# A change to a kernel

A Trainium2 kernel in raw Bass. Each change is traced through the code before it is run; then its result is given, and at the end why.

## The inputs

From the reference program:

~~~python
kernel_name = 'mk_gnn_preln_d1_gnn_r32_4bff94'
_drawn_inputs = setup_inputs
def setup_inputs(seed: int=0):
    np.random.seed(seed)
    _w = jnp.asarray
    def _rec_inputs():
        import jax
        import jax.numpy as jnp
        _gk = jax.random.key(seed)
        x = -1.686e-05 + 1 * jax.random.normal(jax.random.fold_in(_gk, 1), (3125, 160), jnp.float32)
        _s = jax.random.randint(jax.random.fold_in(_gk, 2), (25000,), 0, 3125, jnp.int32)
        _d = jax.random.randint(jax.random.fold_in(_gk, 3), (25000,), 0, 3125, jnp.int32)
        _loop = jnp.arange(3125, dtype=jnp.int32)
        src = jnp.concatenate([_s, _d, _loop])
        dst = jnp.concatenate([_d, _s, _loop])
        _o = jnp.argsort(dst, stable=True)
        src = src[_o]
        dst = dst[_o]
        edge_attr_4 = -0.000107899 + 1.00008 * jax.random.normal(jax.random.fold_in(_gk, 11), (53125, 4), jnp.float32)
        edge_attr_8 = jax.random.uniform(jax.random.fold_in(_gk, 12), (53125, 8), jnp.float32, 0.0, 1)
        return (x, src, dst, edge_attr_4, edge_attr_8)
    x, src, dst, edge_attr_4, edge_attr_8 = _rec_inputs()
    def _L0_gnn_setup():
        import jax, jax.numpy as jnp
        import numpy as np
        N = 50000
        E = 25000
        MUL0 = 64
        MUL1 = 32
        NB = 8
        HID = 64
        WNUM = MUL0 + MUL0 + MUL1 + MUL1
        D_IN = MUL0 + 3 * MUL1
        AVG_DEG = E / N
        key = jax.random.key(seed)
        ks = jax.random.split(key, 16)
        p = lambda i, s: jax.random.normal(ks[i], s, jnp.float32)
        return {'node_features': p(0, (N, D_IN)), 'edge_sh': p(1, (E, 4)), 'edge_embed': jax.random.uniform(ks[2], (E, NB), jnp.float32), 'W1_s': p(3, (MUL0, MUL0)), 'W1_v': p(4, (MUL1, MUL1)), 'fc_w1': p(5, (NB, HID)), 'fc_b1': jnp.zeros((HID,), jnp.float32), 'fc_w2': p(6, (HID, WNUM)) * 0.1, 'fc_b2': jnp.zeros((WNUM,), jnp.float32), 'W2_s': p(7, (96, 96)), 'W2_v': p(8, (96, MUL1)), 'Wsc_s': p(9, (MUL0, 96)), 'Wsc_v': p(10, (MUL1, MUL1)), 'edge_index': jax.random.randint(ks[11], (2, E), 0, N)}
    _L0_gnn_all = _L0_gnn_setup()
    _L0_gnn_in = {k: v for k, v in _L0_gnn_all.items() if k in ('W1_s', 'W1_v', 'fc_w1', 'fc_b1', 'fc_w2', 'fc_b2', 'W2_s', 'W2_v', 'Wsc_s', 'Wsc_v')}
    del _L0_gnn_all
    return {'x': x, 'src': src, 'dst': dst, 'edge_attr_4': edge_attr_4, 'edge_attr_8': edge_attr_8, 'L0_gnn_W1_s': _L0_gnn_in['W1_s'], 'L0_gnn_W1_v': _L0_gnn_in['W1_v'], 'L0_gnn_fc_w1': _L0_gnn_in['fc_w1'], 'L0_gnn_fc_b1': _L0_gnn_in['fc_b1'], 'L0_gnn_fc_w2': _L0_gnn_in['fc_w2'], 'L0_gnn_fc_b2': _L0_gnn_in['fc_b2'], 'L0_gnn_W2_s': _L0_gnn_in['W2_s'], 'L0_gnn_W2_v': _L0_gnn_in['W2_v'], 'L0_gnn_Wsc_s': _L0_gnn_in['Wsc_s'], 'L0_gnn_Wsc_v': _L0_gnn_in['Wsc_v']}
def setup_inputs(seed=0):
    import zlib
    import numpy as np
    out = dict(_drawn_inputs(seed))
    spreads = {'L0_gnn_fc_b1': (0.0, 0.1), 'L0_gnn_fc_b2': (0.0, 0.1)}
    factors = {}
    for name, (base, spread) in spreads.items():
        noise = np.random.default_rng([zlib.crc32(name.encode()), seed]).standard_normal(out[name].shape)
        drawn = base * np.exp(spread * noise) if base else spread * noise
        out[name] = jnp.asarray(drawn.astype(out[name].dtype))
    for name, factor in factors.items():
        out[name] = (out[name] * factor).astype(out[name].dtype)
    return out
~~~

## The kernel

This version passes the check below. Parts that the changes do not touch are left out, as marked.

~~~python
from contextlib import ExitStack
import concourse.bass as bass
from concourse import mybir
F32 = mybir.dt.float32
I32 = mybir.dt.int32
ALU = mybir.AluOpType
ACT = mybir.ActivationFunctionType
AX = mybir.AxisListType
N = 3125
E = 53125
D = 160
S0, V0, NC = 64, 32, 3
VD = V0 * NC
NB, HID, WN = 8, 64, 192
TE = 128
QT = 4
NQ = -(-E // (TE * QT))
NT = NQ * QT
EP = NT * TE
SLOTS = 4
NI = NQ // SLOTS
WIN = 16
AC = 4
NTN = 125
NN = N // NTN
WIDE = 112
G = 5
NG = NN // G
LEAD = 3
EPS = 1e-5
ZEROS, ZERO_DMA, ZERO_POOL = 2048, 6144, 9300
WARM_NODES = 17
PC = 320
assert NI * SLOTS == NQ and NN * NTN == N and NG * G == NN and NI - LEAD == NN - 2
def build(nc, x, src_t, dst_t, dst_q, sh_t, emb_t, w1s, w1v, fc1, fb1, fc2, fb2, w2s, w2v, wscs, wscv, out):
    ctx = ExitStack()
    with ctx:
        def sb(name, shape, dt=F32):
            return ctx.enter_context(nc.sbuf_tensor(name, shape, dt))
        def sem(name):
            return ctx.enter_context(nc.semaphore(name))
# ... lines 42 to 49 left out
        w_s = sb("w_s", [VD, S0 + 96])
# ... lines 51 to 53 left out
        fb1_sb = sb("fb1_sb", [2 * HID, 1])
        fc2_sb = sb("fc2_sb", [2 * HID, WN])
        fb2_sb = sb("fb2_sb", [128, WN])
        hid = sb("hid", [128, 2, 2, TE])
        src_sb = sb("src_sb", [128, NT], I32)
# ... lines 59 to 61 left out
        M = sb("M", [128, QT, WIN])
        S = sb("S", [128, 2, QT, WIN, 4])
        base = sb("base", [1, NT])
        base_i = sb("base_i", [1, NT], I32)
        widest_i = sb("widest_i", [1, 1], I32)
        agg = sb("agg", [128, (N + WIN) * AC])
        ps = ctx.enter_context(nc.psum_tensor("ps", [128, 8, 512], F32))
        table = nc.dram_tensor("table", [N, D], F32, kind="Internal").ap()
        dmin_d = nc.dram_tensor("dmin_d", [NQ, QT], F32, kind="Internal").ap()
        spread_d = nc.dram_tensor("spread_d", [NQ, QT], F32, kind="Internal").ap()
        agg_v = agg[:, 0:N * AC].rearrange("p (n c) -> p n c", c=AC)
        xv = x.rearrange("(t p) d -> p t d", p=NTN)
        tablev = table.rearrange("(t p) d -> p t d", p=NTN)
        def vec(ap):
            return ap.rearrange("p (m c) -> p c m", c=NC)
        tmp = ctx.enter_context(ExitStack())
        def sbt(name, shape, dt=F32):
            return tmp.enter_context(nc.sbuf_tensor(name, shape, dt))
        ident = sbt("ident", [128, 128])
        zero = sbt("zero", [128, 1])
        zeros = sbt("zeros", [128, ZEROS])
        eps = sbt("eps", [NTN, 1])
        root = sbt("root", [NTN, 1])
        prod = sbt("prod", [NTN, NN, D])
        stats = sbt("stats", [NTN, NN, 6])
        meanvar = sbt("meanvar", [NTN, NN, 2])
        rstd = sbt("rstd", [NTN, NN])
        nmr = sbt("nmr", [NTN, NN])
        w_v_in = sbt("w_v_in", [VD, 2, V0])
        w_tab = sbt("w_tab", [VD, 128])
        own_c = sbt("own_c", [VD, NC])
        dst_sb = sbt("dst_sb", [128, NT], I32)
        minb = sbt("minb", [128, NT])
        dq = sbt("dq", [NQ, QT, TE], I32)
        dmin = sbt("dmin", [NQ, QT])
        dmax = sbt("dmax", [NQ, QT])
        spread = sbt("spread", [NQ, QT])
        qrow = sbt("qrow", [NQ, 1])
        early = sbt("early", [NQ, QT])
        spreadrow = sbt("spreadrow", [1, NT])
        widest = sbt("widest", [1, 1])
        s_x = [sem(f"s_x{g}") for g in range(NG)]
        s_idx, s_dq, s_wn, s_wo, s_oz = (sem("s_" + n) for n in ("idx", "dq", "wn", "wo", "oz"))
        s_pz, s_ident, s_iota, s_agg, s_zero, s_clear, s_cact = (
            sem("s_" + n) for n in ("pz", "ident", "iota", "agg", "zero", "clear", "cact"))
        s_stat, s_std, s_rstd, s_z, s_hT, s_hTsb = (sem("s_" + n) for n in ("stat", "std", "rstd", "z", "hT", "hTsb"))
        s_tstat = sem("s_tstat")
        s_prod, s_sb, s_tabw, s_own, s_scaled, s_dve = (
            sem("s_" + n) for n in ("prod", "sb", "tabw", "own", "scaled", "dve"))
        s_mm, s_mmout, s_mmb, s_spread = (sem("s_" + n) for n in ("mm", "mmout", "mmb", "spread"))
# ... lines 112 to 122 left out
        stores = [(0, 6, 3), (6, 12, 6), (12, 18, 9), (18, 22, 11), (22, NN, 13)]
        TABLE_IN = 32 * len(stores)
        def hT_ps(t):
            return ps[0:VD, t % 4, 0:2 * NTN].rearrange("p (a n) -> p a n", a=2)
        def prod_ps(t):
            return ps[0:NTN, 4 + (t // 2) % 4, 256 * (t % 2):256 * (t % 2) + S0 + 128]
        def pair_ps(k):
            return ps[0:NTN, 4 + k % 4, :].rearrange("p (t d) -> p t d", d=256)[:, :, 0:D]
        with nc.Block() as block:
            @block.sync
            def _(sp):
                for g in range(NG):
                    for lo, hi in ((0, WIDE), (WIDE, NTN)):
                        sp.dma_start(x_sb[lo:hi, g * G:g * G + G, :], xv[lo:hi, g * G:g * G + G, :]).then_inc(s_x[g], 16)
                sp.dma_start(dq[:, :, :], dst_q).then_inc(s_dq, 16)
                sp.dma_start(src_sb[:, :], src_t).then_inc(s_idx, 16)
                sp.dma_start(dst_sb[:, :], dst_t).then_inc(s_idx, 16)
                sp.dma_start(sh_sb[:, :, :], sh_t).then_inc(s_idx, 16)
                sp.wait_ge(s_agg, 1)
                for lo in range(0, ZERO_DMA, ZEROS):
                    sp.dma_start(agg[:, lo:lo + ZEROS], zeros[:, :]).then_inc(s_clear, 16)
                sp.wait_ge(s_oz, 1)
                for dst, w in other_loads:
                    sp.dma_start(dst, w).then_inc(s_wo, 16)
                for t0, t1, pairs in stores:
                    sp.wait_ge(s_sb, pairs)
                    for lo, hi in ((0, WIDE), (WIDE, NTN)):
                        sp.dma_start(tablev[lo:hi, t0:t1, :], prod[lo:hi, t0:t1, :]).then_inc(s_tabw, 16)
            @block.gpsimd
            def _(pool):
                nc.gpsimd.memset(ident[:, :], 0.0).then_inc(s_ident, 1)
                pool.wait_ge(s_ident, 1)
                nc.gpsimd.affine_select(out=ident[:, :], in_=ident[:, :], compare_op=ALU.not_equal, fill=1.0, base=0,
                                        pattern=[[-1, 128]], channel_multiplier=1).then_inc(s_ident, 1)
                nc.gpsimd.iota(qrow[:, :], pattern=[[0, 1]], base=0, channel_multiplier=NTN,
                               allow_small_or_imprecise_dtypes=True).then_inc(s_iota, 1)
                nc.gpsimd.memset(fc1_sb[:, :], 0.0)
                nc.gpsimd.memset(wo_s[:, :], 0.0).then_inc(s_oz, 1)
                nc.gpsimd.memset(dstrel[:, NT:], 0.0)
                nc.gpsimd.iota(iota[:, :], pattern=[[1, WIN]], base=0, channel_multiplier=0,
                               allow_small_or_imprecise_dtypes=True).then_inc(s_iota, 1)
                nc.gpsimd.memset(zeros[:, :], 0.0).then_inc(s_agg, 1)
                pool.wait_ge(s_mm, 1)
                nc.gpsimd.dma_start(dmin_d, dmin[:, :]).then_inc(s_mmout, 16)
                nc.gpsimd.dma_start(spread_d, spread[:, :]).then_inc(s_mmout, 16)
                pool.wait_ge(s_mmout, 32)
                flat = dmin_d.rearrange("q t -> (q t)").unsqueeze(0)
                nc.gpsimd.dma_start(minb[:, :], flat.broadcast_to([128, NT])).then_inc(s_mmb, 16)
                nc.gpsimd.dma_start(base[:, :], flat).then_inc(s_mmb, 16)
                nc.gpsimd.dma_start(spreadrow[:, :], spread_d.rearrange("q t -> (q t)").unsqueeze(0)).then_inc(
                    s_mmb, 16)
                pool.wait_ge(s_spread, 1)
                nc.gpsimd.memset(agg[:, ZERO_DMA:ZERO_POOL], 0.0).then_inc(s_agg, 1)
                pool.wait_ge(s_iota, 2)
                pool.wait_ge(s_agg, 2)
                pool.wait_ge(s_clear, 16 * (ZERO_DMA // ZEROS))
            @block.scalar
            def _(act):
                for dst, w in node_loads:
                    act.dma_start(dst, w).then_inc(s_wn, 16)
                act.wait_ge(s_zero, 2)
                nc.scalar.activation(root[:, :], eps[:, :], ACT.Sqrt)
                act.wait_ge(s_own, 2)
                act.wait_ge(s_wn, 16 * len(node_loads))
                nc.scalar.activation(w_s[0:S0, :], w_s[0:S0, :], ACT.Copy, scale=S0 ** -0.5)
                for comp in range(NC):
                    ins = nc.scalar.activation(w_tab[:, V0 * comp:V0 * (comp + 1)], w_v_in[:, 0, :], ACT.Copy,
                                               scale=own_c[:, comp:comp + 1])
                ins.then_inc(s_scaled, 1)
                def h_columns(t):
                    act.wait_ge(s_hT, t + 1)
                    nc.scalar.activation(hT[:, t, :, :], hT_ps(t), ACT.Relu).then_inc(s_hTsb, 1)
                def products(k):
                    t1 = min(2 * k + 2, NN)
                    act.wait_ge(s_prod, t1)
                    nc.scalar.copy(prod[:, 2 * k:t1, :], pair_ps(k)[:, 0:t1 - 2 * k, :]).then_inc(s_sb, 1)
                def clear(lo, hi):
                    nc.scalar.copy(agg[:, lo:hi], zero[:, 0:1].broadcast_to([128, hi - lo])).then_inc(s_cact, 1)
                def std(g):
                    act.wait_ge(s_stat, g + 1)
                    sl = slice(g * G, g * G + G)
                    nc.scalar.activation(rstd[:, sl], meanvar[:, sl, 1], ACT.Sqrt, bias=eps[:, 0:1]).then_inc(s_std, 1)
                std(0)
                for t in range(NN):
                    h_columns(t)
                    if t % G == 2 and t // G + 1 < NG:
                        std(t // G + 1)
                    if t % 2 == 1 and t >= 3:
                        products((t - 3) // 2)
                for k in range((NN - 3) // 2, (NN + 1) // 2):
                    products(k)
                clear(ZERO_POOL, (N + WIN) * AC)
                act.wait_ge(s_cact, 1)
            @block.vector
            def _(dve):
                chain = [0]
                def link(ins):
                    chain[0] += 1
                    ins.then_inc(s_dve, 1)
                    dve.wait_ge(s_dve, chain[0])
                def tile_stats(g):
# ... lines 224 to 242 left out
                def minima():
# ... lines 244 to 250 left out
                    link(nc.vector.tensor_scalar(early[:, :], early[:, :], float(NTN * (SLOTS * (LEAD - 1) - 2)), float(WIN),
                                                 ALU.is_gt, ALU.mult))
                    nc.vector.tensor_tensor(spread[:, :], spread[:, :], early[:, :], ALU.add).then_inc(s_mm, 1)
                def output_weights():
                    dve.wait_ge(s_wo, 16 * len(other_loads))
                    dve.wait_ge(s_wn, 16 * len(node_loads))
                    nc.vector.tensor_tensor(w_own[:, :, :], w_v_in[:, 1, :].unsqueeze(1).broadcast_to([VD, NC, V0]),
                                            own_c[:, :].unsqueeze(2).broadcast_to([VD, NC, V0]), ALU.mult)
                    for ap, k in ((wo_v[:, :], c), (wo_s[0:96, :], c), (wo_s[96:128, :], c * 3.0 ** -0.5)):
                        nc.vector.tensor_scalar_mul(ap, ap, k)
                def windows():
                    dve.wait_ge(s_idx, 48)
                    dve.wait_ge(s_mmb, 48)
                    link(nc.vector.scalar_tensor_tensor(dstrel[:, 0:NT], dst_sb[:, :], float(WIN), minb[:, :],
                                                        ALU.add, ALU.subtract))
                    nc.vector.tensor_scalar_add(base[:, :], base[:, :], -float(WIN))
                    link(nc.vector.tensor_reduce(widest[:, :], spreadrow[:, :], AX.X, ALU.max))
                    nc.vector.tensor_scalar_add(widest_i[:, :], widest[:, :], 1.0).then_inc(s_spread, 1)
                    dve.wait_ge(s_spread, 1)
                nc.vector.memset(zero[:, :], 0.0).then_inc(s_zero, 1)
                nc.vector.memset(eps[:, :], EPS).then_inc(s_zero, 1)
                nc.vector.memset(ps[64:96, 0:4, 0:2 * NTN], 0.0).then_inc(s_pz, 1)
                nc.vector.memset(w_s[S0:VD, :], 0.0)
                b, c = V0 ** -0.5, (2.0 / 96.0) ** 0.5
                nc.vector.memset(w_tab[:, V0 * NC:], 0.0).then_inc(s_own, 1)
                dve.wait_ge(s_ident, 2)
                link(nc.vector.tensor_reduce(own_c[:, :], ident[0:VD, 0:VD].rearrange("p (m c) -> p c m", c=NC),
# ... lines 278 to 292 left out
                    if g == 1:
                        minima()
                output_weights()
                windows()
            @block.tensor
            def _(pe):
                pe.wait_ge(s_ident, 2)
                for _ in range(WARM_NODES):
                    nc.tensor.matmul(ps[:, 7, 0:128], ident[:, :], ident[:, :], start=True, stop=True)
                pe.wait_ge(s_pz, 1)
                for t in range(NN + 2):
                    if t < NN:
                        pe.wait_ge(s_z, t + 1)
                        if t >= 4:
                            pe.wait_ge(s_hTsb, t - 3)
                        nc.tensor.transpose(hT_ps(t)[0:S0, 0, :], z_sb[:, t, 0:S0], ident[0:NTN, 0:NTN])
                        nc.tensor.transpose(hT_ps(t)[:, 1, :], z_sb[:, t, S0:D],
                                            ident[0:NTN, 0:NTN]).then_inc(s_hT, 1)
                    if t >= 2:
                        u = t - 2
                        if u == 0:
                            pe.wait_ge(s_scaled, 1)
                        pe.wait_ge(s_hTsb, u + 1)
                        if u >= 8:
                            pe.wait_ge(s_sb, u // 2 - 3)
                        nc.tensor.matmul(prod_ps(u)[:, 0:128], hT[:, u, 0, :], w_s[:, 0:128], start=True, stop=True)
                        nc.tensor.matmul(prod_ps(u)[:, S0:S0 + 128], hT[:, u, 1, :], w_tab[:, :],
                                         start=True, stop=True).then_inc(s_prod, 1)
        tmp.close()
        gath = sb("gath", [128, SLOTS, QT, D])
        P = sb("P", [128, 2, QT, PC])
        aggT = sb("aggT", [128, AC, NTN])
        hTt = sb("hTt", [VD, 2, NTN])
        gates = [sb(f"gates{k}", [NTN, V0]) for k in range(3)]
        xh = [sb(f"xh{k}", [NTN, D]) for k in range(3)]
        res = [sb(f"res{k}", [NTN, D]) for k in range(3)]
        p_emb = [sem(f"p_emb{u}") for u in range(SLOTS)]
        p_gath = [sem(f"p_gath{u}") for u in range(SLOTS)]
        p_last = [sem(f"p_last{j}") for j in range(QT)]
        p_hidps, p_hid, p_w, p_prod, p_S, p_out, p_agg, p_win = (
            sem("p_" + n) for n in ("hidps", "hid", "w", "prod", "S", "out", "agg", "win"))
        p_prime, p_seed, p_M = (sem("p_" + n) for n in ("prime", "seed", "M"))
        n_cols, n_ps, n_act, n_xh, n_gate, n_res, n_out = (
            sem("n_" + n) for n in ("cols", "ps", "act", "xh", "gate", "res", "out"))
        pass_sems = p_emb + p_gath + p_last + [p_prime, p_seed, p_M, p_hidps, p_hid, p_w, p_prod, p_S, p_out, p_agg, p_win,
                                      n_cols, n_ps, n_act, n_xh, n_gate, n_res, n_out]
        def hid_ps(g):
            return ps[:, g, 0:TE]
        hid_both = ps[:, 0:2, 0:TE]
        def w_ps(u):
            return ps[:, 2 + 2 * (u % 2):4 + 2 * (u % 2), :].rearrange("p b (j w) -> p (b j) w", j=2)
        def out_ps(q):
            bank = 0 if isinstance(q, int) and q == NQ - 2 else 6
            return ps[:, bank, 0:QT * WIN * AC].rearrange("p (j n c) -> p j n c", j=QT, c=AC)
# ... lines 347 to 350 left out
        def of(t):
            return 0 if not isinstance(t, int) or t < NN - 2 else t - (NN - 3)
        end = nc.values_load(widest_i[0:1, 0:1], min_val=1, max_val=N + WIN,
                             skip_runtime_bounds_check_because="dst lies in [0, N)")
        def passes():
            with nc.Block() as block:
                @block.sync
                def _(sp):
                    def step(i, u):
                        q = i * SLOTS + u
                        if not (isinstance(i, int) and i == 0):
                            sp.wait_ge(p_hidps, q - SLOTS + 1)
                        sp.dma_start(emb[:, u, :], emb_t[:, bass.ds(q * TE, TE)]).then_inc(p_emb[u], 16)
                    def store(t):
                        sp.wait_ge(n_res, t + 1)
                        sp.dma_start(out[bass.ds(t * NTN, NTN), :], res[of(t)][:, :]).then_inc(n_out, 16)
                    for i in range(LEAD + 1):
                        for u in range(SLOTS):
                            step(i, u)
                    with sp.Fori(LEAD + 1, NI) as i:
                        for u in range(SLOTS):
                            step(i, u)
                            if u == 1:
                                store(i - LEAD - 1)
                    store(NN - 3)
                    store(NN - 2)
                    sp.wait_ge(n_res, NN)
                    sp.dma_start(out[N - NTN:N - NTN + WIDE, :], res[2][0:WIDE, :]).then_inc(n_out, 16)
                    sp.wait_ge(n_out, 16 * NN + 16)
                @block.gpsimd
                def _(pool):
                    pool.wait_ge(s_tabw, TABLE_IN)
                    for q in range(NQ):
                        u = q % SLOTS
                        if q >= SLOTS:
                            pool.wait_ge(p_prod, q - SLOTS + 1)
                        for j in range(QT):
                            t = q * QT + j
                            landed = p_gath[u] if q < NQ - 1 else p_last[j]
                            nc.gpsimd.indirect_dma_start(
                                gath[:, u, j, :], None, table,
                                bass.IndirectOffsetOnAxis(ap=src_sb[:, t:t + 1], axis=0)).then_inc(landed, 16)
                    for u in range(SLOTS):
                        pool.wait_ge(p_gath[u], (NI - u // (SLOTS - 1)) * (16 * QT))
                    for j in range(QT):
                        pool.wait_ge(p_last[j], 16)
                @block.scalar
                def _(act):
                    def node_columns(t, added):
                        act.wait_ge(p_agg, added)
                        if not (isinstance(t, int) and t == 0):
                            act.wait_ge(n_ps, t)
                        nc.scalar.copy(aggT[:, :, :], agg[:, bass.ds(t * (NTN * AC), NTN * AC)].rearrange(
                            "p (n c) -> p c n", c=AC))
                        nc.scalar.copy(hTt.rearrange("p a n -> p (a n)"),
                                       hT_flat[:, bass.ds(t * (2 * NTN), 2 * NTN)]).then_inc(n_cols, 1)
                    def node_tile(t):
                        k = of(t)
                        act.wait_ge(n_ps, t + 1)
                        if not (isinstance(t, int) and (t == 0 or k)):
                            act.wait_ge(n_out, t * 16)
                        nc.scalar.activation(gates[k][:, :], o_ps[k][:, S0:96], ACT.Silu)
                        nc.scalar.activation(res[k][:, 0:S0], o_ps[k][:, 0:S0], ACT.Silu).then_inc(n_act, 1)
                    def step(i, u, tile=None):
                        q = i * SLOTS + u
                        act.wait_ge(p_hidps, q + 1)
                        if not (isinstance(i, int) and q < 2):
                            act.wait_ge(p_w, q - 1)
                        nc.scalar.activation(hid[:, u % 2, :, :], hid_both, ACT.Silu, bias=fb1_sb[:, 0:1]).then_inc(p_hid, 1)
                        if isinstance(i, int) and i == 0 and u < 2:
                            act.wait_ge(p_prime, 2 * u + 2)
                        else:
                            act.wait_ge(p_prod, q - 1)
                        nc.scalar.copy(w_ps(u)[:, :, 0:WN],
                                       fb2_sb[:, :].unsqueeze(1).broadcast_to([128, QT, WN])).then_inc(p_seed, 1)
                        if tile is not None and u == 0:
                            node_columns(tile, q * QT - 2 * QT)
                        if tile is not None and u == 1:
                            node_tile(tile)
                    for i in range(LEAD + 1):
                        for u in range(SLOTS):
                            step(i, u, i - LEAD if i >= LEAD else None)
                    with act.Fori(LEAD + 1, NI) as i:
                        for u in range(SLOTS):
                            step(i, u, i - LEAD)
                    node_columns(NN - 2, (NQ - 2) * QT)
                    node_tile(NN - 2)
                    node_tile(NN - 1)
                    act.wait_ge(n_res, NN)
                    act.dma_start(out[N - NTN + WIDE:N, :], res[2][WIDE:NTN, :]).then_inc(n_out, 16)
                @block.vector
                def _(dve):
# ... lines 443 to 455 left out
                    def selectors(q, u):
                        dve.wait_ge(p_M, q + 1)
                        nc.vector.tensor_tensor(
                            S[:, u % 2, :, :, :], M[:, :, :].unsqueeze(3).broadcast_to([128, QT, WIN, 4]),
                            sh_sb[:, bass.ds(q * QT, QT), :].unsqueeze(2).broadcast_to([128, QT, WIN, 4]),
                            ALU.mult).then_inc(p_S, 1)
                    def products(i, q, u):
                        dve.wait_ge(p_gath[u], (i + 1) * (16 * QT))
                        dve.wait_ge(p_w, q + 1)
                        w, g, pu = w_ps(u), gath[:, u, :, :], P[:, u % 2, :, :]
                        nc.vector.tensor_tensor(pu[:, :, 0:128].rearrange("p j (a m) -> p j a m", a=2),
                                                w[:, :, 0:128].rearrange("p j (a m) -> p j a m", a=2),
                                                g[:, :, 0:S0].unsqueeze(2).broadcast_to([128, QT, 2, S0]), ALU.mult)
                        for a in range(2):
                            lo = 128 + V0 * a
                            ins = nc.vector.tensor_tensor(
                                pu[:, :, 128:PC].rearrange("p j (c a m) -> p j c a m", c=NC, a=2)[:, :, :, a, :],
                                w[:, :, lo:lo + V0].unsqueeze(2).broadcast_to([128, QT, NC, V0]),
                                g[:, :, S0:D].rearrange("p j (c m) -> p j c m", c=NC), ALU.mult)
                        ins.then_inc(p_prod, 1)
                    def last_products(j):
                        u = SLOTS - 1
                        dve.wait_ge(p_last[j], 16)
                        dve.wait_ge(p_w, NQ)
                        w, g, pj = w_ps(u)[:, j, :], gath[:, u, j, :], P[:, u % 2, j, :]
                        nc.vector.tensor_tensor(
# ... lines 482 to 510 left out
                    def with_input(t):
                        if not (isinstance(t, int) and (t == 0 or of(t))):
                            dve.wait_ge(n_res, t)
                        nc.vector.scalar_tensor_tensor(xh[of(t)][:, :], z_flat[:, bass.ds(t * D, D)], 0.0,
                                                       x_flat[:, bass.ds(t * D, D)], ALU.max, ALU.add).then_inc(n_xh, 1)
                    def gated(t):
                        dve.wait_ge(n_act, t + 1)
                        g = gates[of(t)][:, :].unsqueeze(1).broadcast_to([NTN, NC, V0])
                        v = o_ps[of(t)][:, 96:192].rearrange("p (c m) -> p c m", c=NC)
                        nc.vector.tensor_tensor(vec(res[of(t)][:, S0:D]), v, g, ALU.mult).then_inc(n_gate, 1)
                    def residual(t):
                        dve.wait_ge(n_xh, t + 1)
                        dve.wait_ge(n_gate, t + 1)
                        r = res[of(t)][:, :]
                        nc.vector.tensor_tensor(r, r, xh[of(t)][:, :], ALU.add).then_inc(n_res, 1)
                    def step(i, u, tile=None):
                        q = i * SLOTS + u
                        if isinstance(i, int) and q < 2:
                            matches(q)
                            selectors(q, u)
                        else:
                            cols = columns(q - 2)
                            if tile is not None and u == 0:
                                dve.wait_ge(n_cols, tile + 1)
                            add_windows(q - 2, u, cols)
                        if isinstance(i, int) and q == NQ - 1:
                            return last(tile)
                        products(i, q, u)
                        if tile is not None:
                            if u == 1:
                                with_input(tile)
                            if u == 2:
                                gated(tile)
                            if u == 3:
                                residual(tile)
                    def last(tile):
                        residual(tile)
                        last_products(0)
# ... lines 549 to 562 left out
                    for i in range(LEAD + 1):
                        for u in range(SLOTS):
                            step(i, u, i - LEAD if i >= LEAD else None)
                    with dve.Fori(LEAD + 1, NI - 1) as i:
                        for u in range(SLOTS):
                            step(i, u, i - LEAD)
                    for u in range(SLOTS):
                        step(NI - 1, u, NI - 1 - LEAD)
                    dve.wait_ge(p_agg, NT)
                @block.tensor
                def _(pe):
                    def prime(bank):
                        nc.tensor.matmul(ps[:, bank, 0:256 + WN], x_flat[:, 0:128], x_flat[:, 0:256 + WN],
                                         start=True, stop=True).then_inc(p_prime, 1)
                    def hidden(i, q, u):
                        pe.wait_ge(p_emb[u], (i + 1) * 16)
                        if not (isinstance(q, int) and q < 1):
                            pe.wait_ge(p_hid, q)
                        for g in range(2):
                            r = slice(32 * g, 32 * g + 2 * NB)
                            ins = nc.tensor.matmul(hid_ps(g), fc1_sb[r, :], emb[r, u, :], start=True, stop=True)
                        ins.then_inc(p_hidps, 1)
                    def weights(q, u):
                        pe.wait_ge(p_hid, q + 1)
                        pe.wait_ge(p_seed, q + 1)
                        for g in range(2):
                            for h in range(2):
# ... lines 590 to 629 left out
                    def node_tile(t):
                        pe.wait_ge(n_cols, t + 1)
                        if not (isinstance(t, int) and t == 0):
                            pe.wait_ge(n_gate, t)
                        own_part(o_ps[0], hTt[:, 0, :], hTt[:, 1, :])
                        sums_part(o_ps[0], [aggT[:, k, :] for k in range(AC)])
                    def step(i, u, tile=None):
                        q = i * SLOTS + u
                        first = isinstance(i, int) and i == 0
                        hidden(i, q, u)
                        if not (first and u < 1):
                            weights(q - 1, u - 1)
                        if not (first and u < 2):
                            scatter(q - 2, u)
                        if tile is not None and u == 1:
                            node_tile(tile)
# ... lines 646 to 671 left out
def kernel(**inputs):
# ... lines 673 to 677 left out
    src = np.pad(a["src"], (0, pad), mode="edge")
# ... lines 679 to 698 left out
    aps = [nc.dram_tensor(k, v.shape, mybir.dt.from_np(v.dtype), kind="ExternalInput").ap() for k, v in arrays.items()]
    o = nc.dram_tensor("out", (N, D), F32, kind="ExternalOutput").ap()
# ... lines 701 to 704 left out
~~~

## The check

Each version is built for the chip and then run in the instruction-level simulator with its race detector on. The run must end, and the outputs must be finite and agree with the reference within bounds. A version can fail by a data race, a semaphore race, a deadlock, NaN or inf, wrong values, a read of memory that it has not written, or a refusal by the build. The simulator fills memory that was never written with NaN and refuses most reads of bytes that still belong to an earlier tile. The race detector takes semaphore waits and drains, with what follows from them, as order. Queue order serves between TensorE's matmuls and transposes, except in the row-tile case below; on another engine it does not order a compute instruction's write after an earlier compute instruction's read, whatever the distance. It also counts as data races, when nothing orders them, two engines on one PSUM bank and 32-partition quadrant, reads included; two matmuls from different row tiles of one tiling mode into one bank and quadrant; and two Pool instructions in which different Q7 cores both read or both write the same 16 partitions, the cores being counted from each operand's start partition. A wait on an engine's compute instruction covers its earlier compute instructions. Most reads of SBUF or PSUM bytes last written under another tensor's name are refused, padding included.

## Change 1, to the kernel above

~~~diff
--- before.py
+++ after.py
@@ -28,9 +28,13 @@
 NG = NN // G
 LEAD = 3
 EPS = 1e-5
-ZEROS, ZERO_DMA, ZERO_POOL = 2048, 6144, 9300
+ZEROS, ZERO_DMA = 2048, 6144
 WARM_NODES = 17
 PC = 320
+RAW_FROM = 2
+NR = NI - RAW_FROM
+RG = 6
+assert NR % RG == 0
 assert NI * SLOTS == NQ and NN * NTN == N and NG * G == NN and NI - LEAD == NN - 2
 def build(nc, x, src_t, dst_t, dst_q, sh_t, emb_t, w1s, w1v, fc1, fb1, fc2, fb2, w2s, w2v, wscs, wscv, out):
     ctx = ExitStack()
@@ -66,6 +70,15 @@
         widest_i = sb("widest_i", [1, 1], I32)
         agg = sb("agg", [128, (N + WIN) * AC])
         ps = ctx.enter_context(nc.psum_tensor("ps", [128, 8, 512], F32))
+        ident = sb("ident", [128, 128])
+        w_tab = sb("w_tab", [VD, 128])
+        eps = sb("eps", [128, 1])
+        raw_flat = sb("raw", [128, NR * D])
+        raw = raw_flat.rearrange("p (r d) -> p r d", d=D)
+        raw_stats = sb("raw_stats", [128, NR, 6])
+        raw_mv = sb("raw_mv", [128, NR, 2])
+        raw_mean = sb("raw_mean", [128, NR])
+        raw_rstd = sb("raw_rstd", [128, NR])
         table = nc.dram_tensor("table", [N, D], F32, kind="Internal").ap()
         dmin_d = nc.dram_tensor("dmin_d", [NQ, QT], F32, kind="Internal").ap()
         spread_d = nc.dram_tensor("spread_d", [NQ, QT], F32, kind="Internal").ap()
@@ -77,10 +90,8 @@
         tmp = ctx.enter_context(ExitStack())
         def sbt(name, shape, dt=F32):
             return tmp.enter_context(nc.sbuf_tensor(name, shape, dt))
-        ident = sbt("ident", [128, 128])
         zero = sbt("zero", [128, 1])
         zeros = sbt("zeros", [128, ZEROS])
-        eps = sbt("eps", [NTN, 1])
         root = sbt("root", [NTN, 1])
         prod = sbt("prod", [NTN, NN, D])
         stats = sbt("stats", [NTN, NN, 6])
@@ -88,7 +99,6 @@
         rstd = sbt("rstd", [NTN, NN])
         nmr = sbt("nmr", [NTN, NN])
         w_v_in = sbt("w_v_in", [VD, 2, V0])
-        w_tab = sbt("w_tab", [VD, 128])
         own_c = sbt("own_c", [VD, NC])
         dst_sb = sbt("dst_sb", [128, NT], I32)
         minb = sbt("minb", [128, NT])
@@ -101,6 +111,8 @@
         spreadrow = sbt("spreadrow", [1, NT])
         widest = sbt("widest", [1, 1])
         s_x = [sem(f"s_x{g}") for g in range(NG)]
+        s_raw = [sem(f"s_raw{g}") for g in range(NR // RG)]
+        s_src, s_rstat, s_rmv, s_rstd2, s_rinv = (sem("s_" + n) for n in ("src", "rstat", "rmv", "rstd2", "rinv"))
         s_idx, s_dq, s_wn, s_wo, s_oz = (sem("s_" + n) for n in ("idx", "dq", "wn", "wo", "oz"))
         s_pz, s_ident, s_iota, s_agg, s_zero, s_clear, s_cact = (
             sem("s_" + n) for n in ("pz", "ident", "iota", "agg", "zero", "clear", "cact"))
@@ -131,11 +143,11 @@
         with nc.Block() as block:
             @block.sync
             def _(sp):
+                sp.dma_start(src_sb[:, :], src_t).then_inc(s_src, 16)
                 for g in range(NG):
                     for lo, hi in ((0, WIDE), (WIDE, NTN)):
                         sp.dma_start(x_sb[lo:hi, g * G:g * G + G, :], xv[lo:hi, g * G:g * G + G, :]).then_inc(s_x[g], 16)
                 sp.dma_start(dq[:, :, :], dst_q).then_inc(s_dq, 16)
-                sp.dma_start(src_sb[:, :], src_t).then_inc(s_idx, 16)
                 sp.dma_start(dst_sb[:, :], dst_t).then_inc(s_idx, 16)
                 sp.dma_start(sh_sb[:, :, :], sh_t).then_inc(s_idx, 16)
                 sp.wait_ge(s_agg, 1)
@@ -144,7 +156,17 @@
                 sp.wait_ge(s_oz, 1)
                 for dst, w in other_loads:
                     sp.dma_start(dst, w).then_inc(s_wo, 16)
-                for t0, t1, pairs in stores:
+                for k, (t0, t1, pairs) in enumerate(stores):
+                    if k == 1:
+                        sp.wait_ge(s_mm, 1)
+                        sp.dma_start(dmin_d, dmin[:, :]).then_inc(s_mmout, 16)
+                        sp.dma_start(spread_d, spread[:, :]).then_inc(s_mmout, 16)
+                        sp.wait_ge(s_mmout, 32)
+                        flat = dmin_d.rearrange("q t -> (q t)").unsqueeze(0)
+                        sp.dma_start(minb[:, :], flat.broadcast_to([128, NT])).then_inc(s_mmb, 16)
+                        sp.dma_start(base[:, :], flat).then_inc(s_mmb, 16)
+                        sp.dma_start(spreadrow[:, :], spread_d.rearrange("q t -> (q t)").unsqueeze(0)).then_inc(
+                            s_mmb, 16)
                     sp.wait_ge(s_sb, pairs)
                     for lo, hi in ((0, WIDE), (WIDE, NTN)):
                         sp.dma_start(tablev[lo:hi, t0:t1, :], prod[lo:hi, t0:t1, :]).then_inc(s_tabw, 16)
@@ -162,26 +184,21 @@
                 nc.gpsimd.iota(iota[:, :], pattern=[[1, WIN]], base=0, channel_multiplier=0,
                                allow_small_or_imprecise_dtypes=True).then_inc(s_iota, 1)
                 nc.gpsimd.memset(zeros[:, :], 0.0).then_inc(s_agg, 1)
-                pool.wait_ge(s_mm, 1)
-                nc.gpsimd.dma_start(dmin_d, dmin[:, :]).then_inc(s_mmout, 16)
-                nc.gpsimd.dma_start(spread_d, spread[:, :]).then_inc(s_mmout, 16)
-                pool.wait_ge(s_mmout, 32)
-                flat = dmin_d.rearrange("q t -> (q t)").unsqueeze(0)
-                nc.gpsimd.dma_start(minb[:, :], flat.broadcast_to([128, NT])).then_inc(s_mmb, 16)
-                nc.gpsimd.dma_start(base[:, :], flat).then_inc(s_mmb, 16)
-                nc.gpsimd.dma_start(spreadrow[:, :], spread_d.rearrange("q t -> (q t)").unsqueeze(0)).then_inc(
-                    s_mmb, 16)
-                pool.wait_ge(s_spread, 1)
-                nc.gpsimd.memset(agg[:, ZERO_DMA:ZERO_POOL], 0.0).then_inc(s_agg, 1)
+                pool.wait_ge(s_src, 16)
+                for r in range(NR):
+                    t = (RAW_FROM + r) * SLOTS * QT + SLOTS * QT - 1
+                    nc.gpsimd.indirect_dma_start(
+                        raw[:, r, :], None, x,
+                        bass.IndirectOffsetOnAxis(ap=src_sb[:, t:t + 1], axis=0)).then_inc(s_raw[r // RG], 16)
                 pool.wait_ge(s_iota, 2)
-                pool.wait_ge(s_agg, 2)
+                pool.wait_ge(s_agg, 1)
                 pool.wait_ge(s_clear, 16 * (ZERO_DMA // ZEROS))
             @block.scalar
             def _(act):
                 for dst, w in node_loads:
                     act.dma_start(dst, w).then_inc(s_wn, 16)
                 act.wait_ge(s_zero, 2)
-                nc.scalar.activation(root[:, :], eps[:, :], ACT.Sqrt)
+                nc.scalar.activation(root[:, :], eps[0:NTN, :], ACT.Sqrt)
                 act.wait_ge(s_own, 2)
                 act.wait_ge(s_wn, 16 * len(node_loads))
                 nc.scalar.activation(w_s[0:S0, :], w_s[0:S0, :], ACT.Copy, scale=S0 ** -0.5)
@@ -201,7 +218,11 @@
                 def std(g):
                     act.wait_ge(s_stat, g + 1)
                     sl = slice(g * G, g * G + G)
-                    nc.scalar.activation(rstd[:, sl], meanvar[:, sl, 1], ACT.Sqrt, bias=eps[:, 0:1]).then_inc(s_std, 1)
+                    nc.scalar.activation(rstd[:, sl], meanvar[:, sl, 1], ACT.Sqrt, bias=eps[0:NTN, 0:1]).then_inc(s_std, 1)
+                def raw_std(g):
+                    act.wait_ge(s_rmv, g + 1)
+                    sl = slice(g * RG, g * RG + RG)
+                    nc.scalar.activation(raw_rstd[:, sl], raw_mv[:, sl, 1], ACT.Sqrt, bias=eps[:, 0:1]).then_inc(s_rstd2, 1)
                 std(0)
                 for t in range(NN):
                     h_columns(t)
@@ -211,7 +232,9 @@
                         products((t - 3) // 2)
                 for k in range((NN - 3) // 2, (NN + 1) // 2):
                     products(k)
-                clear(ZERO_POOL, (N + WIN) * AC)
+                clear(ZERO_DMA, (N + WIN) * AC)
+                for g in range(NR // RG - 1):
+                    raw_std(g)
                 act.wait_ge(s_cact, 1)
             @block.vector
             def _(dve):
@@ -258,8 +281,21 @@
                                             own_c[:, :].unsqueeze(2).broadcast_to([VD, NC, V0]), ALU.mult)
                     for ap, k in ((wo_v[:, :], c), (wo_s[0:96, :], c), (wo_s[96:128, :], c * 3.0 ** -0.5)):
                         nc.vector.tensor_scalar_mul(ap, ap, k)
+                def raw_moments(g):
+                    dve.wait_ge(s_raw[g], 16 * RG)
+                    for r in range(g * RG, g * RG + RG):
+                        nc.vector.bn_stats(raw_stats[:, r, :], raw[:, r, :]).then_inc(s_rstat, 1)
+                    dve.wait_ge(s_rstat, g * RG + RG)
+                    for r in range(g * RG, g * RG + RG):
+                        ins = nc.vector.bn_aggr(raw_mv[:, r, :], raw_stats[:, r, :])
+                    ins.then_inc(s_rmv, 1)
+                def raw_scale(g):
+                    sl = slice(g * RG, g * RG + RG)
+                    dve.wait_ge(s_rstd2, g + 1)
+                    nc.vector.reciprocal(raw_rstd[:, sl], raw_rstd[:, sl])
+                    nc.vector.tensor_copy(raw_mean[:, sl], raw_mv[:, sl, 0]).then_inc(s_rinv, 1)
                 def windows():
-                    dve.wait_ge(s_idx, 48)
+                    dve.wait_ge(s_idx, 32)
                     dve.wait_ge(s_mmb, 48)
                     link(nc.vector.scalar_tensor_tensor(dstrel[:, 0:NT], dst_sb[:, :], float(WIN), minb[:, :],
                                                         ALU.add, ALU.subtract))
@@ -293,7 +329,13 @@
                     if g == 1:
                         minima()
                 output_weights()
+                raw_moments(0)
                 windows()
+                for g in range(1, NR // RG - 1):
+                    raw_moments(g)
+                for g in range(NR // RG - 1):
+                    raw_scale(g)
+                dve.wait_ge(s_rinv, NR // RG - 1)
             @block.tensor
             def _(pe):
                 pe.wait_ge(s_ident, 2)
@@ -321,6 +363,8 @@
         tmp.close()
         gath = sb("gath", [128, SLOTS, QT, D])
         P = sb("P", [128, 2, QT, PC])
+        hr = sb("hr", [128, D])
+        hrT = sb("hrT", [VD, 2, TE])
         aggT = sb("aggT", [128, AC, NTN])
         hTt = sb("hTt", [VD, 2, NTN])
         gates = [sb(f"gates{k}", [NTN, V0]) for k in range(3)]
@@ -331,14 +375,22 @@
         p_last = [sem(f"p_last{j}") for j in range(QT)]
         p_hidps, p_hid, p_w, p_prod, p_S, p_out, p_agg, p_win = (
             sem("p_" + n) for n in ("hidps", "hid", "w", "prod", "S", "out", "agg", "win"))
+        p_rmv, p_rstd, p_rinv, p_rsub, p_rh = (sem("p_" + n) for n in ("rmv", "rstd", "rinv", "rsub", "rh"))
         p_prime, p_seed, p_M = (sem("p_" + n) for n in ("prime", "seed", "M"))
         n_cols, n_ps, n_act, n_xh, n_gate, n_res, n_out = (
             sem("n_" + n) for n in ("cols", "ps", "act", "xh", "gate", "res", "out"))
-        pass_sems = p_emb + p_gath + p_last + [p_prime, p_seed, p_M, p_hidps, p_hid, p_w, p_prod, p_S, p_out, p_agg, p_win,
+        pass_sems = p_emb + p_gath + p_last + [p_rmv, p_rstd, p_rinv, p_rsub, p_rh, p_prime, p_seed, p_M, p_hidps, p_hid, p_w, p_prod, p_S, p_out, p_agg, p_win,
                                       n_cols, n_ps, n_act, n_xh, n_gate, n_res, n_out]
         def hid_ps(g):
             return ps[:, g, 0:TE]
         hid_both = ps[:, 0:2, 0:TE]
+        rawT_ps = ps[0:VD, 0:2, TE:2 * TE]
+        raw_ps = ps[:, 1, 2 * TE:2 * TE + D]
+        def landed(i, u):
+            whole = (i + 1) * (16 * QT)
+            if u < SLOTS - 1 or isinstance(i, int) and i < RAW_FROM:
+                return whole
+            return i * (16 * QT - 16) + 16 * (QT + RAW_FROM - 1)
         def w_ps(u):
             return ps[:, 2 + 2 * (u % 2):4 + 2 * (u % 2), :].rearrange("p b (j w) -> p (b j) w", j=2)
         def out_ps(q):
@@ -384,15 +436,16 @@
                         u = q % SLOTS
                         if q >= SLOTS:
                             pool.wait_ge(p_prod, q - SLOTS + 1)
-                        for j in range(QT):
+                        raw_tile = u == SLOTS - 1 and q // SLOTS >= RAW_FROM
+                        for j in range(QT - raw_tile):
                             t = q * QT + j
-                            landed = p_gath[u] if q < NQ - 1 else p_last[j]
+                            arrived = p_gath[u] if q < NQ - 1 else p_last[j]
                             nc.gpsimd.indirect_dma_start(
                                 gath[:, u, j, :], None, table,
-                                bass.IndirectOffsetOnAxis(ap=src_sb[:, t:t + 1], axis=0)).then_inc(landed, 16)
+                                bass.IndirectOffsetOnAxis(ap=src_sb[:, t:t + 1], axis=0)).then_inc(arrived, 16)
                     for u in range(SLOTS):
-                        pool.wait_ge(p_gath[u], (NI - u // (SLOTS - 1)) * (16 * QT))
-                    for j in range(QT):
+                        pool.wait_ge(p_gath[u], landed(NI - 1 - u // (SLOTS - 1), u))
+                    for j in range(QT - 1):
                         pool.wait_ge(p_last[j], 16)
                 @block.scalar
                 def _(act):
@@ -416,7 +469,14 @@
                         act.wait_ge(p_hidps, q + 1)
                         if not (isinstance(i, int) and q < 2):
                             act.wait_ge(p_w, q - 1)
-                        nc.scalar.activation(hid[:, u % 2, :, :], hid_both, ACT.Silu, bias=fb1_sb[:, 0:1]).then_inc(p_hid, 1)
+                        ins = nc.scalar.activation(hid[:, u % 2, :, :], hid_both, ACT.Silu, bias=fb1_sb[:, 0:1])
+                        with_raw = not (isinstance(i, int) and i < RAW_FROM)
+                        if with_raw and u == 1:
+                            ins = nc.scalar.copy(hrT[:, :, :], rawT_ps)
+                        if with_raw and u == 2:
+                            act.wait_ge(p_prod, q - 2)
+                            ins = nc.scalar.copy(gath[:, SLOTS - 1, QT - 1, :], raw_ps)
+                        ins.then_inc(p_hid, 1)
                         if isinstance(i, int) and i == 0 and u < 2:
                             act.wait_ge(p_prime, 2 * u + 2)
                         else:
@@ -427,9 +487,16 @@
                             node_columns(tile, q * QT - 2 * QT)
                         if tile is not None and u == 1:
                             node_tile(tile)
+                    def last_raw_std():
+                        g = NR // RG - 1
+                        act.wait_ge(p_rmv, 1)
+                        nc.scalar.activation(raw_rstd[:, g * RG:], raw_mv[:, g * RG:, 1], ACT.Sqrt,
+                                             bias=eps[:, 0:1]).then_inc(p_rstd, 1)
                     for i in range(LEAD + 1):
                         for u in range(SLOTS):
                             step(i, u, i - LEAD if i >= LEAD else None)
+                        if i == 0:
+                            last_raw_std()
                     with act.Fori(LEAD + 1, NI) as i:
                         for u in range(SLOTS):
                             step(i, u, i - LEAD)
@@ -460,7 +527,7 @@
                             sh_sb[:, bass.ds(q * QT, QT), :].unsqueeze(2).broadcast_to([128, QT, WIN, 4]),
                             ALU.mult).then_inc(p_S, 1)
                     def products(i, q, u):
-                        dve.wait_ge(p_gath[u], (i + 1) * (16 * QT))
+                        dve.wait_ge(p_gath[u], landed(i, u))
                         dve.wait_ge(p_w, q + 1)
                         w, g, pu = w_ps(u), gath[:, u, :, :], P[:, u % 2, :, :]
                         nc.vector.tensor_tensor(pu[:, :, 0:128].rearrange("p j (a m) -> p j a m", a=2),
@@ -475,7 +542,8 @@
                         ins.then_inc(p_prod, 1)
                     def last_products(j):
                         u = SLOTS - 1
-                        dve.wait_ge(p_last[j], 16)
+                        if j < QT - 1:
+                            dve.wait_ge(p_last[j], 16)
                         dve.wait_ge(p_w, NQ)
                         w, g, pj = w_ps(u)[:, j, :], gath[:, u, j, :], P[:, u % 2, j, :]
                         nc.vector.tensor_tensor(
@@ -523,6 +591,30 @@
                         dve.wait_ge(n_gate, t + 1)
                         r = res[of(t)][:, :]
                         nc.vector.tensor_tensor(r, r, xh[of(t)][:, :], ALU.add).then_inc(n_res, 1)
+                    def last_raw_moments():
+                        g = NR // RG - 1
+                        dve.wait_ge(s_raw[g], 16 * RG)
+                        for r in range(g * RG, NR):
+                            nc.vector.bn_stats(raw_stats[:, r, :], raw[:, r, :]).then_inc(p_rsub, 1)
+                        dve.wait_ge(p_rsub, RG)
+                        for r in range(g * RG, NR):
+                            ins = nc.vector.bn_aggr(raw_mv[:, r, :], raw_stats[:, r, :])
+                        ins.then_inc(p_rmv, 1)
+                    def last_raw_scale():
+                        sl = slice(NR - RG, NR)
+                        dve.wait_ge(p_rstd, 1)
+                        nc.vector.reciprocal(raw_rstd[:, sl], raw_rstd[:, sl])
+                        nc.vector.tensor_copy(raw_mean[:, sl], raw_mv[:, sl, 0]).then_inc(p_rinv, 1)
+                        dve.wait_ge(p_rinv, 1)
+                    def raw_rows(i):
+                        r = i - RAW_FROM
+                        nc.vector.tensor_tensor(hr[:, :], raw_flat[:, bass.ds(r * D, D)],
+                                                raw_mean[:, bass.ds(r, 1)].broadcast_to([128, D]),
+                                                ALU.subtract).then_inc(p_rsub, 1)
+                        dve.wait_ge(p_rsub, r + 1 + RG)
+                        nc.vector.scalar_tensor_tensor(hr[:, :], hr[:, :], 0.0,
+                                                       raw_rstd[:, bass.ds(r, 1)].broadcast_to([128, D]),
+                                                       ALU.max, ALU.mult).then_inc(p_rh, 1)
                     def step(i, u, tile=None):
                         q = i * SLOTS + u
                         if isinstance(i, int) and q < 2:
@@ -541,6 +633,11 @@
                                 with_input(tile)
                             if u == 2:
                                 gated(tile)
+                        if u == 2 and not (isinstance(i, int) and (i < RAW_FROM - 1 or i == NI - 1)):
+                            if not (isinstance(i, int) and i < RAW_FROM):
+                                dve.wait_ge(p_hidps, q)
+                            raw_rows(i + 1)
+                        if tile is not None:
                             if u == 3:
                                 residual(tile)
                     def last(tile):
@@ -563,6 +660,10 @@
                     for i in range(LEAD + 1):
                         for u in range(SLOTS):
                             step(i, u, i - LEAD if i >= LEAD else None)
+                            if i == 0 and u == 0:
+                                last_raw_moments()
+                            if i == 1 and u == 0:
+                                last_raw_scale()
                     with dve.Fori(LEAD + 1, NI - 1) as i:
                         for u in range(SLOTS):
                             step(i, u, i - LEAD)
@@ -575,12 +676,21 @@
                         nc.tensor.matmul(ps[:, bank, 0:256 + WN], x_flat[:, 0:128], x_flat[:, 0:256 + WN],
                                          start=True, stop=True).then_inc(p_prime, 1)
                     def hidden(i, q, u):
+                        with_raw = not (isinstance(i, int) and i < RAW_FROM)
+                        if with_raw and u == 1:
+                            pe.wait_ge(p_rh, i - RAW_FROM + 1)
                         pe.wait_ge(p_emb[u], (i + 1) * 16)
                         if not (isinstance(q, int) and q < 1):
                             pe.wait_ge(p_hid, q)
                         for g in range(2):
                             r = slice(32 * g, 32 * g + 2 * NB)
                             ins = nc.tensor.matmul(hid_ps(g), fc1_sb[r, :], emb[r, u, :], start=True, stop=True)
+                        if with_raw and u == 1:
+                            nc.tensor.transpose(rawT_ps[0:S0, 0, :], hr[:, 0:S0], ident[:, :])
+                            ins = nc.tensor.transpose(rawT_ps[:, 1, :], hr[:, S0:D], ident[:, :])
+                        if with_raw and u == 2:
+                            nc.tensor.matmul(raw_ps[:, 0:S0], hrT[0:S0, 0, :], w_s[0:S0, 0:S0], start=True, stop=True)
+                            ins = nc.tensor.matmul(raw_ps[:, S0:D], hrT[:, 1, :], w_tab[:, 0:VD], start=True, stop=True)
                         ins.then_inc(p_hidps, 1)
                     def weights(q, u):
                         pe.wait_ge(p_hid, q + 1)
~~~

### Trace

1. The diff, in order.
 - Constants: `ZERO_POOL` goes; `RAW_FROM = 2`, `NR = 24`, `RG = 6` come in (NQ = 104, NT = 416, NI = 26, NN = 25).
 - `ident`, `w_tab` and `eps` become long-lived, `eps` now with 128 rows. New SBUF: `raw`, `raw_stats`, `raw_mv`, `raw_mean`, `raw_rstd`.
 - New semaphores: `s_raw[0..3]`, `s_src`, `s_rstat`, `s_rmv`, `s_rstd2`, `s_rinv`.
 - Sync: `src_sb` is loaded first on `s_src`; the dmin/spread round trip moves in from Pool. Pool: 24 indirect gathers from `x`; its `agg` memset goes.
 - ScalarE: `clear(ZERO_DMA, ...)` and `raw_std`. VectorE: `raw_moments`, `raw_scale`, and `s_idx` 48 becomes 32.
 - Passes: `hr`, `hrT`, five `p_r*` semaphores, `rawT_ps` (banks 0-1, columns 128:256, rows 0:96), `raw_ps` (bank 1, columns 256:416), `landed`.
 - Pool skips one gather per trip; ScalarE copies `hrT` at u=1 and `gath[:, 3, 3, :]` at u=2; VectorE gains `raw_rows`; TensorE gains two transposes and two matmuls in `hidden`.

2. Space. `raw` is 24·160·4 = 15360 B; the remaining new or moved long-lived tensors add about 2 KB, and `hr` and `hrT` 1664 B. With `agg` at 50256 B and the x, z and hT buffers taken from their evident shapes, the larger phase is about 180 KB against about 208 KiB usable. It is not near the limit.

3. Gather indices. `t = (2+r)*16 + 15` gives 47 at r=0, 63 at r=1 and 415 at r=23, which is NT−1. `src_sb` is waited with `s_src` 16 on Pool before use. `s_idx` now counts two DMAs, so 32 is full.

4. Moved round trip. Sync waits `s_mm` 1 at k=1, then `s_mmout` 32, then posts `s_mmb` three times; `windows` waits 48. Can it deadlock? `s_mm` comes from `minima` at g=1; the store waits need only ScalarE products, fed by the normalising loop before `windows`. `raw_moments(0)` needs only Pool gathers. No cycle.

5. `agg` clearing. Sync covers 0:6144 in three 2048-wide DMAs; ScalarE covers 6144:12564 and waits `s_cact` 1. Nothing is left uncovered. Pool's wait on `s_agg` falls to 1, matching its one remaining increment.

6. Moments. `raw_moments(g)` waits `s_raw[g]` 96, then `s_rstat` 6, 12, 18 before `bn_aggr`. `raw_std` waits `s_rmv` g+1; `raw_scale` waits `s_rstd2` g+1; `s_rinv` 3 closes the block. Group 3 uses `p_rsub` 6, `p_rmv` 1, `p_rstd` 1, `p_rinv` 1. ScalarE reaches `last_raw_std` after i=0, and VectorE waits for it after step (1,0). ScalarE's step (0,3) wants only `p_prod` 2 and `p_w` 2, so both advance.

7. `landed` for u=3: i=1 gives 128; i=2 gives 96+80 = 176 = 128+48; i=24 gives 1232 = 128+23·48. Those agree with three gathers per trip. The last quad uses `p_last[0..2]`, and the wait for j=3 is dropped accordingly.

8. `hr`. `raw_rows(2)` runs in step (1,2) with r=0 and waits `p_rsub` 7 = 6+1. At i=2 it first waits `p_hidps` 10, which covers `hidden` of q=9, the transposes of the old rows. TensorE at i=2, u=1 waits `p_rh` 1; at i=25 it waits 24, posted in step (24,2). `max(x−mean, 0)*rstd` equals relu of the normalised row, since rstd is positive. Counts agree.

9. `gath[:, 3, 3, :]`. Is an old reader passed over? At i=2, u=2, q=10, ScalarE waits `p_prod` 8, so products of q=7 have finished, the last use of the slot. The reader at q=11 waits `p_w` 12; `weights` waits `p_hid` 12, posted after the copy of q=10. For q=103, `p_w` 104 carries the same chain.

10. PSUM order in banks 0 and 1. `hidden` for q+1 waits `p_hid` q+1, and that increment now sits on the last ScalarE read of the step. ScalarE waits `p_hidps`, which sits on the last TensorE instruction; the Trainium skill's TensorE page states that matmuls complete in program order. The hidden matmuls have K=16 at rows 0 and 32, while the transposes have K=128 and the raw matmuls K=64 and 96, so they are not two row tiles of one mode. `hrT` is read after `p_hid` and rewritten a trip later behind `p_hidps`. No conflict.

11. Who writes every byte that `nc.scalar.copy(hrT[:, :, :], rawT_ps)` reads? It reads `ps[0:96, 0:2, 128:256]`. Bank 1 is written by `rawT_ps[:, 1, :]` on all 96 rows. Bank 0 is written by `rawT_ps[0:S0, 0, :]` on rows 0:64 only. Rows 64:96 of bank 0, columns 128:256, therefore depend on earlier writes.

12. Candidates for those rows. `nc.vector.memset(ps[64:96, 0:4, 0:2 * NTN], 0.0)` covers columns 0:250. The preamble transposes `hT_ps(t)[:, 1, :]` cover columns 125:250. `hid_ps(0)` covers 0:128. Warm-up uses bank 7, `prod_ps` banks 4 to 7, `w_ps` banks 2 to 5. `out_ps` uses bank 0 only for q = NQ−2, at the end. Columns 250 to 255 of rows 64:96 have no writer in the printed lines.

13. Could priming close it? `prime(bank)` writes columns 0:448 of a bank on all partitions, but its calls are left out. ScalarE waits `p_prime` 2 for its first seed and 4 for its second, which fits the four seeded banks 2,3 then 4,5. Nothing printed asks for bank 0. The PSUM page of the Trainium skill speaks of touched quadrants for the written bits, but of data left untouched on unnamed partitions, so the 64-row transpose does not fill them.

14. Consequence. At i=2, u=1 (q=9) ScalarE reads 32 rows × 6 columns never written. The results land in `hrT[64:96, 0, 122:128]`, which `hrT[0:S0, 0, :]` does not consume, so the output need not carry the NaN. The read itself is still of unwritten memory, which the check counts as a failure.

15. Remaining operands. `raw_ps` is 160 fp32 at column 256, inside bank 1, with both column ranges written. `w_tab[:, 0:VD]` is filled by the three ScalarE copies. `eps` is memset on 128 rows. These close.

16. Forecast. The waits and counts hold together; the one fault found is the 128-wide transpose read over rows zeroed only to column 250. It is met on every schedule at the first raw trip, as a read of never-written PSUM, seen as NaN if reported by value. The reservations are the left-out prime calls and the fact that the bytes are never consumed.

Verdict before the run: it reads memory that it has not written, or goes out of bounds (chance of passing: 22 in 100).

### Result

The version read memory that it had not written, or went out of bounds.

~~~text
RuntimeError: Attempt to read data for psum tensor ps (id: 1) accessed memory that's partially uninitialized
~~~

## Trying a fix

Steps 11 to 14 found it: the refused tensor `ps` is what `nc.scalar.copy(hrT[:, :, :], rawT_ps)` reads, with rows 64:96 of bank 0 unwritten at columns 250:256. The repair can initialise those six columns; the existing zeroing memset already covers their neighbours and needs only a larger bound.

~~~diff
--- before.py
+++ after.py
@@ -306,5 +306,5 @@
                 nc.vector.memset(zero[:, :], 0.0).then_inc(s_zero, 1)
                 nc.vector.memset(eps[:, :], EPS).then_inc(s_zero, 1)
-                nc.vector.memset(ps[64:96, 0:4, 0:2 * NTN], 0.0).then_inc(s_pz, 1)
+                nc.vector.memset(ps[64:96, 0:4, 0:2 * TE], 0.0).then_inc(s_pz, 1)
                 nc.vector.memset(w_s[S0:VD, :], 0.0)
                 b, c = V0 ** -0.5, (2.0 / 96.0) ** 0.5
~~~

The memset now reaches column 256, the end of `rawT_ps`, on rows 64:96 of bank 0. TensorE still waits `s_pz` 1 before it writes those banks, and no count or allocation changes. The stale rows are finite and `hrT[0:S0, 0, :]` never consumes them. What remains is a fault that the early stop hid, in the raw rows, the moved round trip or left-out lines; the printed counts close, so a pass is likely. Chance of passing: 85 in 100.

The patched version passed the check.

The run confirms that the six columns were the only fault met; the patched version was not run on a chip. The patch cures it by writing the bytes before they are read. It adds no wait and gives up no part of the change; the memset grows by 24 elements per row. Splitting the `hrT` copy, so that bank 0 is read on rows 0 to 63 alone, would be another place, at one more ScalarE instruction (not run).

## Why change 1 failed

The deciding rule is the check's: a copy that reads never-written SBUF or PSUM bytes fails, whether or not the bytes are consumed. Before change 1, the reads through `hT_ps` took exactly columns 0 to 249, so the same memset sufficed. By the code, only the checker objects; on a chip the copy would take leftover PSUM data that nothing uses (not run), so the patch changes no value that the kernel goes on to use.

The trace in hindsight. The forecast was right, and by the real cause. Step 12 decided it, on the rows that step 11 had singled out; the patched version, which differs in the memset's bound alone, passes.

In step 6 the word "only" is wrong: ScalarE's step (0,3) also waits `p_hidps` 4, by `act.wait_ge(p_hidps, q + 1)`; the verdict does not turn on it.

Step 13 rested on left-out prime calls. The refusal, with the pass of the patched version, settles that doubt: nothing else had filled the gap. It also settles step 14's reservation, since the simulator refuses the read although the bytes are never consumed. The 180 KB total in step 2 rests partly on left-out allocations.

To carry over. When a new PSUM view is copied whole but one of its blocks is written on fewer rows, check that the memset covering the remaining rows spans the new view's columns; here a zeroing sized by `2 * NTN` fell six columns short of one sized by `2 * TE`.
